# A change to a kernel

A Trainium2 kernel in raw Bass. Each change is traced through the code before it is run; then its result is given, and at the end why.

## The inputs

From the reference program:

~~~python
kernel_name = 'mk_dlrm_tower_d1_rec_r8_b34b01'
~~~

The reference program's inputs, by name, type and shape:

~~~text
r_dense_t: float32 [2048, 256]
ids: int32 [2048, 26]
tbl_0: float32 [1000, 64]
tbl_1: float32 [1000, 64]
tbl_2: float32 [1000, 64]
tbl_3: float32 [125000, 64]
tbl_4: float32 [12500, 64]
tbl_5: float32 [12500, 64]
tbl_6: float32 [12500, 64]
tbl_7: float32 [1000, 64]
tbl_8: float32 [12500, 64]
tbl_9: float32 [12500, 64]
tbl_10: float32 [1000, 64]
tbl_11: float32 [125000, 64]
tbl_12: float32 [125000, 64]
tbl_13: float32 [12500, 64]
tbl_14: float32 [12500, 64]
tbl_15: float32 [1000, 64]
tbl_16: float32 [1250, 64]
tbl_17: float32 [12500, 64]
tbl_18: float32 [1000, 64]
tbl_19: float32 [1000, 64]
tbl_20: float32 [1250, 64]
tbl_21: float32 [1000, 64]
tbl_22: float32 [1000, 64]
tbl_23: float32 [1250, 64]
tbl_24: float32 [1000, 64]
tbl_25: float32 [1250, 64]
W_top1: float32 [768, 512]
b_top1: float32 [512]
W_top2: float32 [512, 256]
b_top2: float32 [256]
W_top3: float32 [256, 1]
L0_rec_Wd: float32 [128, 256]
L0_rec_gd: float32 [128]
L0_rec_bd: float32 [128]
L0_rec_Ws: float32 [128, 64]
L0_rec_gs: float32 [128]
L0_rec_bs: float32 [128]
L0_rec_Wsi: float32 [32, 26]
L0_rec_gsi: float32 [32]
L0_rec_bsi: float32 [32]
L0_rec_Wl: float32 [512, 528]
L0_rec_gl: float32 [512]
L0_rec_bl: float32 [512]
~~~

## The kernel

This version passes the check below. Parts that the changes do not touch are left out, as marked.

~~~python
from contextlib import ExitStack
import numpy as np
import concourse.bass as bass
from concourse import mybir
F32 = mybir.dt.float32
I32 = mybir.dt.int32
ALU = mybir.AluOpType
ACT = mybir.ActivationFunctionType
AX = mybir.AxisListType.X
EPS = 1e-5
VOCAB = [1000, 1000, 1000, 125000, 12500, 12500, 12500, 1000, 12500, 12500, 1000, 125000, 125000,
         12500, 12500, 1000, 1250, 12500, 1000, 1000, 1250, 1000, 1000, 1250, 1000, 1250]
B = 2048
NF = len(VOCAB)
D = 64
E = 128
NP = 32
DD = 256
ML = 512
USED = 384
H1, H2 = 512, 256
SQ = 4
ROWS = SQ * NF
GU = 8
SU = SQ * GU
UB = 4
SB = UB * SU
GB = UB * GU
NB = B // SB
NG = B // SQ
SLOTS = NP + 2
KC = 5
NK = 18
ZROW = NP * SLOTS
PACK = 384
ZPAD = 3 + NP * (SLOTS + 1)
COL_SUM, COL_ONE, COL_ONES = 31, 63, 64
def pair_at(p, k):
    row, slot = divmod(p * SLOTS + 2 + p + k, SLOTS)
    if row >= NP or slot < 2 or slot - 2 == row:
        return None
    return max(row, slot - 2), min(row, slot - 2)
# ... lines 43 to 46 left out
        if pair is None or pair in taken:
# ... lines 48 to 56 left out
def dlrm_kernel(nc, a):
    scratch = nc.dram_tensor("products", (NB, 128, GB, SLOTS), F32, kind="Internal").ap()
    with ExitStack() as ctx:
        def sb(name, shape, dt=F32):
            return ctx.enter_context(nc.sbuf_tensor(name, shape, dt))
        def pb(name):
            return ctx.enter_context(nc.psum_tensor(name, [128, 512], F32))
        def sem(name):
            return ctx.enter_context(nc.semaphore(name))
        eye = sb("eye", [128, 128])
        centre = sb("centre", [128, 128])
        masks = sb("masks", [128, 3, KC, 128])
        row_base = sb("row_base", [ROWS, 1])
        last_one = sb("last_one", [ROWS, D + 1])
        ws = sb("ws", [E, D])
        gs_bs = sb("gs_bs", [E, 2])
        wc = sb("wc", [E, D])
        wc_gs = sb("wc_gs", [E, D + 1])
        wy = sb("wy", [D + 1, E])
        gram = sb("gram", [128, 128])
        wsi = sb("wsi", [ROWS, SQ, NP])
        wsi_sum = sb("wsi_sum", [ROWS, SQ])
        wsi_c = sb("wsi_c", [ROWS, SQ, NP])
        wd = sb("wd", [128, 2, E])
        gd_b = sb("gd_b", [128, E])
# ... lines 82 to 101 left out
        prod = sb("prod", [ROWS, GU, D])
        var_e = sb("var_e", [ROWS, GU])
        var_g = sb("var_g", [ROWS, GU])
        sd_e = sb("sd_e", [ROWS, GU])
        rs_e = sb("rs_e", [ROWS, GU])
        rows_n = sb("rows_n", [ROWS, GU, D])
        ut = sb("ut", [D + 1, GU, SQ * NP])
        y_sq = sb("y_sq", [E, SU, NP])
        y_sum = sb("y_sum", [E, SU])
        y_sd = sb("y_sd", [E, SU])
        y_rs = sb("y_rs", [E, SU])
        feat = sb("feat", [E, UB, SU, SLOTS])
        zs = sb("zs", [128, 2, GU, SLOTS])
# ... lines 115 to 123 left out
        x_full = sb("x_full", [128, E])
# ... lines 125 to 135 left out
        eps_col = sb("eps_col", [128, 1])
        p_t, p_q, p_u, p_z, p_a, p_b = (pb(n) for n in ("p_t", "p_q", "p_u", "p_z", "p_a", "p_b"))
        p_y = ctx.enter_context(nc.psum_tensor("p_y", [128, 1024], F32))
# ... lines 139 to 142 left out
        first_in = sem("first_in")
        x_weights_in = sem("x_weights_in")
# ... lines 145 to 152 left out
        prepared = sem("prepared")
# ... lines 154 to 166 left out
        var_ready = sem("var_ready")
        sd_ready = sem("sd_ready")
        rs_ready = sem("rs_ready")
        rows_ready = sem("rows_ready")
        u_done = sem("u_done")
        ut_ready = sem("ut_ready")
        y_done = sem("y_done")
        sq_ready = sem("sq_ready")
        y_summed = sem("y_summed")
        y_sd_ready = sem("y_sd_ready")
        y_rs_ready = sem("y_rs_ready")
        y_ready = sem("y_ready")
        z_done = sem("z_done")
# ... lines 180 to 183 left out
        dt_ready = sem("dt_ready")
        x_done = sem("x_done")
# ... lines 186 to 188 left out
        x_ready = sem("x_ready")
        xt_done = sem("xt_done")
        xt_ready = sem("xt_ready")
# ... lines 192 to 212 left out
        out_stored = sem("out_stored")
        def after(eng, semaphore, count):
            if not isinstance(count, int) or count > 0:
                eng.wait_ge(semaphore, count)
        def stages(n):
            return n < NB, 1 <= n <= NB, 2 <= n
        def iterations(eng, body, peel=False):
            body(0, 0)
            body(1, 1)
            with eng.Fori(2, NB - 1 if peel else NB) as i:
                body(i, 2)
            if peel:
                body(NB - 1, NB - 1)
            body(NB, NB)
            body(NB + 1, NB + 1)
        def present(n, j):
            units, layer, _ = stages(n)
            return units, (layer if j < 1 else units), (layer if j < 2 else units)
        N_FIRST, N_X, N_TOP = 5, 3, 10
        block = ctx.enter_context(nc.Block())
        @block.sync
        def _(sp):
            sp.dma_start(ids[:], a["ids"].rearrange("(t g s) f -> g t (s f)", g=128, s=SQ)).then_inc(ids_in, 16)
            sp.dma_start(eye[:], a["eye"]).then_inc(eye_in, 16)
            sp.dma_start(row_base[:], a["row_base"]).then_inc(eye_in, 16)
            sp.dma_start(ws[:], a["Ws"]).then_inc(first_in, 16)
            sp.dma_start(centre[:], a["centre"]).then_inc(first_in, 16)
            sp.dma_start(gs_bs[:], a["gs_bs"]).then_inc(first_in, 16)
            sp.dma_start(wsi[:], a["Wsi_blocks"]).then_inc(first_in, 16)
            sp.dma_start(last_one[:], a["last_one"]).then_inc(first_in, 16)
            dense = a["dense"].rearrange("(n g s) d -> n s g d", g=GB, s=SQ)
            def load_dense(i):
                for s in range(SQ):
                    sp.dma_start(dense_x[32 * s:32 * s + 32, :], dense[i, s]).then_inc(dense_x_in, 16)
            def body(i, n):
                units, layer, top = stages(n)
                if n == 0:
                    load_dense(0)
                    sp.dma_start(wd[:], a["WdT"].rearrange("(c p) e -> p c e", p=128)).then_inc(x_weights_in, 16)
                    sp.dma_start(gd_b[:], a["gd_rows"]).then_inc(x_weights_in, 16)
                    sp.dma_start(bd_b[:], a["bd_rows"]).then_inc(x_weights_in, 16)
                    sp.dma_start(w1z[:], a["W1"][0:USED, :].rearrange("(c p) m -> p c m", p=128)).then_inc(top_weights_in, 16)
                    sp.dma_start(gl_bl[:], a["gl_bl"]).then_inc(top_weights_in, 16)
                    sp.dma_start(b1[:], a["b1"]).then_inc(top_weights_in, 16)
                    sp.dma_start(pair_gb[:], a["pair_gb"]).then_inc(top_weights_in, 16)
                    sp.dma_start(masks[:], a["masks"]).then_inc(top_weights_in, 16)
                    sp.dma_start(wl[:], a["Wl_rows"].rearrange("(c p) m -> p c m", p=128)).then_inc(top_weights_in, 16)
                    sp.dma_start(w1[:, 3:5, :], a["W1"][ML:ML + DD, :].rearrange("(c p) m -> p c m", p=128)
                                 ).then_inc(top_weights_in, 16)
                    sp.dma_start(w2[:], a["W2"].rearrange("(c p) m -> p c m", p=128)).then_inc(top_weights_in, 16)
                    sp.dma_start(b2[:], a["b2"]).then_inc(top_weights_in, 16)
                    sp.dma_start(w3[:], a["W3"]).then_inc(top_weights_in, 16)
                for j in range(UB):
                    if j == 2 and n < NB - 1:
                        sp.wait_ge(dt_put, i + 1)
                        load_dense(i + 1)
                    if present(n, j)[2]:
                        of, quarter = (i - 1 if j < 2 else i), (j - 2) % UB
                        sp.wait_ge(zs_ready, UB * i + j - 1)
                        sp.dma_start(scratch[of, :, GU * quarter:GU * quarter + GU, :],
                                     zs[:, j % 2]).then_inc(z_stored[j % 2], 16)
                    if j == 1 and layer:
                        for m in range(2):
                            sp.wait_ge(z_stored[m], 32 * i)
                        sp.sem_inc(read_begun, 1)
                        for s in range(SQ):
                            sp.dma_start(plain[32 * s:32 * s + 32],
                                         scratch[i - 1, 32 * s:32 * s + 32, :, :].rearrange("p g c -> g p c")
                                         ).then_inc(zb_in, 16)
            iterations(sp, body, peel=True)
            sp.wait_ge(out_ready, NB)
            sp.dma_start(a["out"].rearrange("(a b) c -> a (b c)", a=1),
                         y_row[:].rearrange("p n g s -> p (n g s)")).then_inc(out_stored, 16)
            sp.wait_ge(out_stored, 16)
        @block.gpsimd
        def _(pool):
            def body(i):
                for j in range(UB):
                    pool.wait_ge(index_ready, UB * i + j + 1)
                    pool.sem_inc(gather_begun, 1)
                    for g in range(GU):
                        pool.indirect_dma_start(
                            out=rows[:, j, g, :], out_offset=None, in_=a["table"],
                            in_offset=bass.IndirectOffsetOnAxis(ap=index_now[:, j, g:g + 1], axis=0),
                        ).then_inc(gathered[j], 16)
            body(0)
            with pool.Fori(1, NB) as i:
                body(i)
        @block.tensor
        def _(pe):
            pe.wait_ge(eye_in, 32)
            pe.wait_ge(ids_float, 1)
            for t in range(4):
                last = nc.tensor.transpose(p_a[0:ROWS, 128 * t:128 * t + 128], ids_f[:, t, :], eye[:])
            last.then_inc(ids_turned, 1)
            pe.wait_ge(first_in, 16 * N_FIRST)
            nc.tensor.matmul(p_b[:, 0:D], centre[:], ws[:], start=True, stop=True).then_inc(wc_done, 1)
            pe.wait_ge(wc_ready, 2)
            nc.tensor.transpose(p_t[0:D + 1, 0:E], wc_gs[:], eye[:])
            nc.tensor.matmul(p_q[0:D, 0:D], wc[:], wc[:], start=True, stop=True)
            nc.tensor.matmul(p_q[D:2 * D, 0:D], wc[:], wc[:], start=True, stop=True).then_inc(wy_done, 1)
            pe.wait_ge(wsi_ready, 1)
            nc.tensor.matmul(p_u[0:D + 1, 0:SQ * NP], last_one[:], wsi_c[:].rearrange("r s p -> r (s p)"),
                             start=True, stop=True).then_inc(u_const_done, 1)
            pe.wait_ge(units_ready, 1)
            def body(i, n):
                units, layer, top = stages(n)
                for j in range(UB):
                    k = UB * i + j
                    now, lag1, lag2 = present(n, j)
                    if now:
                        pe.wait_ge(gathered[j], 16 * GU * (i + 1))
                        after(pe, et_ready, k)
                        for m in range(GU // 2):
# ... lines 327 to 331 left out
                        after(pe, zt_ready, i - 1)
                        pe.wait_ge(dense_x_in, 64 * (i + 1))
                        for c in range(2):
                            last = nc.tensor.transpose(p_a[:, 128 * c:128 * c + 128],
                                                       dense_x[:, 128 * c:128 * c + 128], eye[:])
                        last.then_inc(dt_put, 1)
                    if lag1:
                        pe.wait_ge(rows_ready, k)
                        after(pe, ut_ready, 2 * (k - 1))
                        for g in range(GU // 2):
                            for h in range(2):
                                last = nc.tensor.matmul(p_u[D * h:D * h + D, 128 * g:128 * g + 128],
                                                        rows_n[:, GU // 2 * h + g, :],
                                                        wsi_c[:].rearrange("r s p -> r (s p)"), start=True, stop=True)
                        last.then_inc(u_done, 1)
# ... lines 347 to 353 left out
                    if j == 0 and top:
                        pe.wait_ge(z_hat_ready, i - 1)
                        for c in range(3):
                            last = nc.tensor.transpose(p_b[:, 128 * c:128 * c + 128],
                                                       z_hat[:, 128 * c:128 * c + 128], eye[:])
                        last.then_inc(hz_done, 1)
                    if j == 2 and units:
                        pe.wait_ge(x_ready, i + 1)
                        nc.tensor.transpose(p_a[:, 128:256], x_full[:], eye[:]).then_inc(xt_done, 1)
                    if j == 3 and top:
                        pe.wait_ge(h2_ready, 2 * (i - 1))
                        for c in range(2):
                            last = nc.tensor.matmul(p_b[0:1, 256:384], w3[:, c:c + 1], h2[:, c, :],
                                                    start=c == 0, stop=c == 1)
                        last.then_inc(out_done, 1)
                    if j == 3 and layer:
# ... lines 370 to 372 left out
                        if units:
                            pe.wait_ge(xt_ready, i + 1)
                        for k4 in range(16):
                            q = k4 % 4
# ... lines 377 to 379 left out
                        pe.wait_ge(sum_put, i)
                        after(pe, out_ready, i - 1)
                        for q, products in enumerate((skew[:, :, 16], skew[:, :, 17], plain[:, :, 1], plain[:, :, 0])):
                            last = nc.tensor.matmul(p_b[32 * q:32 * q + 32, PACK:PACK + 128], products, eye[:],
                                                    start=True, stop=True)
                        last.then_inc(pack_done, 1)
                    if lag1:
                        after(pe, y_ready, k - 1)
                        for h in range(2):
                            pe.wait_ge(ut_ready, 2 * k - 1 + h)
                            last = nc.tensor.matmul(p_y[:, 512 * h:512 * h + 512], wy[:],
                                                    ut[:, 4 * h:4 * h + 4, :].rearrange("d g c -> d (g c)"),
                                                    start=True, stop=True)
                        last.then_inc(y_done, 1)
                    if j == 0 and units:
                        pe.wait_ge(dt_ready, 2 * (i + 1))
                        pe.wait_ge(x_weights_in, 16 * N_X)
                        for c in range(2):
                            last = nc.tensor.matmul(p_a[:, 0:E], dt[:, c, :], wd[:, c, :], start=c == 0, stop=c == 1)
                        last.then_inc(x_done, 1)
                    if lag2:
                        pe.wait_ge(y_ready, k - 1)
                        pe.wait_ge(xt_ready, i if j < 2 else i + 1)
                        after(pe, zs_ready, k - 2)
                        for g in range(GU):
                            for s in range(SQ):
                                f = feat[:, (j - 2) % UB, SQ * g + s, :]
                                last = nc.tensor.matmul(p_z[32 * s:32 * s + 32, SLOTS * g:SLOTS * g + SLOTS],
                                                        f[:, 2:SLOTS], f, start=True, stop=True)
                        last.then_inc(z_done, 1)
                    if n == 0 and j == 2:
                        pe.wait_ge(top_weights_in, 16 * N_TOP)
                        for m in range(4):
                            for c in range(3):
                                last = nc.tensor.matmul(p_b[:, 128 + m:129 + m], w1z[:, c, 128 * m:128 * m + 128],
                                                        gl_bl[:, 1, c:c + 1], start=c == 0, stop=c == 2)
                        last.then_inc(bl_done, 1)
# ... lines 417 to 421 left out
                    if j == 1 and top:
                        pe.wait_ge(dt_ready, 2 * (i - 1))
                        pe.wait_ge(hz_ready, i - 1)
                        for m in range(4):
# ... lines 426 to 447 left out
        def _(act):
            act.wait_ge(units_ready, 1)
            def body(i, n):
                units, layer, top = stages(n)
                for j in range(UB):
                    k = UB * i + j
                    now, lag1, lag2 = present(n, j)
                    if j == 3 and top:
                        act.wait_ge(h2_done, i - 1)
                        after(act, out_done, i - 2)
                        for m in range(2):
                            nc.scalar.activation(h2[:, m, :], p_b[:, 128 * m:128 * m + 128], ACT.Relu,
                                                 bias=b2[:, m:m + 1]).then_inc(h2_ready, 1)
                    if now:
                        act.wait_ge(et_put, k + 1)
                        after(act, q_done, k)
                        nc.scalar.copy(et[:].rearrange("d m r -> d (m r)"), p_t[:, 0:ROWS * GU // 2]).then_inc(et_ready, 1)
                    if j == 0 and top:
                        act.wait_ge(l_var_ready, i - 1)
                        nc.scalar.activation(l_sd[:], l_mv[:, 1:2], ACT.Sqrt, bias=eps_col[:]).then_inc(l_sd_ready, 1)
                    if j == 1 and layer:
                        act.wait_ge(y_summed, k - 1)
                        nc.scalar.activation(y_sd[:], y_sum[:], ACT.Sqrt, bias=eps_col[:], scale=1.0 / NP).then_inc(y_sd_ready, 1)
                    if lag1:
                        act.wait_ge(u_done, k)
                        after(act, y_done, k - 1)
                        for h in range(2):
                            nc.scalar.copy(ut[0:D, GU // 2 * h:GU // 2 * (h + 1), :].rearrange("d g c -> d (g c)"),
                                           p_u[D * h:D * h + D, :]).then_inc(ut_ready, 1)
                    if j == 0 and units:
                        act.wait_ge(dt_put, i + 1)
                        after(act, x_done, i)
                        nc.scalar.copy(dt[:].rearrange("d c b -> d (c b)"), p_a[:, 0:DD]).then_inc(dt_ready, 1)
                        nc.scalar.copy(dt_all[:, i].rearrange("d c b -> d (c b)"), p_a[:, 0:DD]).then_inc(dt_ready, 1)
                    if j == 0 and top:
                        act.wait_ge(hz_done, i - 1)
                        nc.scalar.copy(hz[:].rearrange("d c b -> d (c b)"), p_b[:, 0:USED]).then_inc(hz_ready, 1)
                    if j == 2 and units:
                        act.wait_ge(xt_done, i + 1)
                        after(act, z_done, UB * i)
                        nc.scalar.copy(feat[:].rearrange("e u (g s) c -> e c s (u g)", s=SQ)[:, 0],
                                       p_a[:, 128:256].rearrange("e (s g) -> e s g", s=SQ)).then_inc(xt_ready, 1)
                    if j == 2 and top:
                        act.wait_ge(h1_done, i - 1)
                        after(act, h2_done, i - 2)
                        for m in range(4):
                            nc.scalar.activation(h1[:, m, :], p_b[:, 128 * m:128 * m + 128], ACT.Relu,
                                                 bias=b1z[:, m:m + 1]).then_inc(h1_ready, 1)
                    if j == 3 and top:
                        act.wait_ge(out_done, i - 1)
                        nc.scalar.copy(y_row[:, i - 2, :, :].rearrange("p g s -> p s g"),
                                       p_b[0:1, 256:384].rearrange("p (s g) -> p s g", s=SQ)).then_inc(out_ready, 1)
                    if now:
                        act.wait_ge(var_ready, k + 1)
                        nc.scalar.activation(sd_e[:], var_g[:], ACT.Sqrt).then_inc(sd_ready, 1)
                    if j == 1 and units:
                        act.wait_ge(x_var_ready, i + 1)
                        nc.scalar.activation(x_sd[:], x_mv[:, 1:2], ACT.Sqrt, bias=eps_col[:]).then_inc(x_sd_ready, 1)
                    if j == 3 and layer:
                        act.wait_ge(zt_done, i)
                        after(act, l_done, i - 1)
                        nc.scalar.copy(zt[:, 0:4, :].rearrange("r c b -> r (c b)"), p_a[:]).then_inc(zt_ready, 1)
                    if lag1:
                        act.wait_ge(y_done, k)
                        after(act, y_summed, k - 1)
                        nc.scalar.activation(y_sq[:].rearrange("e b p -> e (b p)"), p_y[:], ACT.Square).then_inc(sq_ready, 1)
                    if lag2:
                        act.wait_ge(z_done, k - 1)
                        after(act, z_stored[j % 2], 16 * (2 * i + (j - 2) // 2))
                        nc.scalar.copy(zs[:, j % 2].rearrange("r g c -> r (g c)"), p_z[:, 0:GU * SLOTS]).then_inc(zs_ready, 1)
                    if lag1 and j > 0:
                        act.wait_ge(y_summed, k)
                        nc.scalar.activation(y_sd[:], y_sum[:], ACT.Sqrt, bias=eps_col[:], scale=1.0 / NP).then_inc(y_sd_ready, 1)
                    if n == 1 and j == 3:
                        act.wait_ge(top_ready, 1)
            iterations(act, body)
        @block.vector
        def _(dve):
            dve.wait_ge(ids_in, 16)
            nc.vector.tensor_copy(ids_f[:], ids[:]).then_inc(ids_float, 1)
            nc.vector.memset(index[:, NG:], 0).then_inc(prepared, 1)
            nc.vector.memset(eps_col[:], EPS).then_inc(prepared, 1)
            nc.vector.memset(gram[:], 0.0).then_inc(prepared, 1)
            dve.wait_ge(ids_turned, 1)
            nc.vector.tensor_scalar(index[:, 0:NG], p_a[0:ROWS, :], row_base[:], None, ALU.add).then_inc(prepared, 1)
            dve.wait_ge(prepared, 4)
            for j in range(UB):
                nc.vector.tensor_copy(index_now[:, j, :], index[:, GU * j:GU * j + GU]).then_inc(index_ready, 1)
            dve.wait_ge(wc_done, 1)
            nc.vector.tensor_copy(wc[:], p_b[:, 0:D]).then_inc(wc_ready, 1)
            nc.vector.tensor_copy(wc_gs[:, D:D + 1], gs_bs[:, 1:2]).then_inc(prepared, 1)
            dve.wait_ge(prepared, 5)
            nc.vector.tensor_scalar(wc_gs[:, 0:D], p_b[:, 0:D], gs_bs[:, 0:1], None, ALU.mult).then_inc(wc_ready, 1)
            nc.vector.tensor_reduce(wsi_sum[:], wsi[:], AX, ALU.add).then_inc(prepared, 1)
            dve.wait_ge(prepared, 6)
            nc.vector.scalar_tensor_tensor(out=wsi_c[:], in0=wsi_sum[:].unsqueeze(2).to_broadcast([ROWS, SQ, NP]),
                                           scalar=-1.0 / NP, in1=wsi[:], op0=ALU.mult, op1=ALU.add).then_inc(wsi_ready, 1)
            nc.vector.memset(feat[:, :, :, 1], 1.0).then_inc(prepared, 1)
            nc.vector.memset(zb[:], 0.0).then_inc(prepared, 1)
            dve.wait_ge(wy_done, 1)
            nc.vector.tensor_copy(wy[:], p_t[0:D + 1, 0:E]).then_inc(prepared, 1)
            for h in range(2):
                nc.vector.tensor_scalar(gram[D * h:D * h + D, D * h:D * h + D], p_q[D * h:D * h + D, 0:D], 1.0 / E,
                                        None, ALU.mult).then_inc(prepared, 1)
            dve.wait_ge(u_const_done, 1)
            nc.vector.tensor_copy(ut[D:D + 1, :, :], p_u[D:D + 1, 0:SQ * NP].unsqueeze(1).to_broadcast([1, GU, SQ * NP])
                                  ).then_inc(prepared, 1)
            dve.wait_ge(prepared, 12)
            nc.vector.sem_inc(units_ready, 1)
            def prepare_layers(part):
                if part == 0:
                    dve.wait_ge(top_weights_in, 16 * N_TOP)
                    for c in range(3):
                        nc.vector.tensor_scalar(w1[:, c, :], w1z[:, c, :], gl_bl[:, 0, c:c + 1], None, ALU.mult
                                                ).then_inc(prepared, 1)
                    for n, (u, v) in enumerate(((0, 1), (0, 3), (1, 2), (2, 3))):
                        nc.vector.tensor_tensor(pair_x[:, n, :], pair_gb[:, u, :], pair_gb[:, v, :], ALU.mult
                                                ).then_inc(prepared, 1)
                elif part == 1:
                    dve.wait_ge(prepared, 19)
                    for c in range(KC):
                        nc.vector.tensor_scalar(fold[:, c, :], masks[:, 0, c, :], pair_x[:, 1, c:c + 1], None, ALU.mult
                                                ).then_inc(prepared, 1)
                    for c in range(KC):
                        nc.vector.tensor_scalar(wk[:, c, :], wl[:, c, :], pair_x[:, 0, c:c + 1], None, ALU.mult
                                                ).then_inc(prepared, 1)
                elif part == 2:
                    for m in (1, 2):
                        dve.wait_ge(prepared, 24 + KC * m)
                        for c in range(KC):
                            nc.vector.scalar_tensor_tensor(
                                out=fold[:, c, :], in0=masks[:, m, c, :], scalar=pair_x[:, m + 1, c:c + 1],
                                in1=fold[:, c, :], op0=ALU.mult, op1=ALU.add).then_inc(prepared, 1)
                    dve.wait_ge(bl_done, 1)
                    nc.vector.tensor_tensor(b1z[:], p_b[:, 128:132], b1[:], ALU.add).then_inc(prepared, 1)
                    nc.vector.memset(skew[:, NP - 1:NP, 17], 1.0).then_inc(prepared, 1)
                    dve.wait_ge(prepared, 41)
                    nc.vector.sem_inc(fold_ready, 1)
                else:
                    dve.wait_ge(fold_done, 1)
                    nc.vector.tensor_tensor(wk[:, KC - 1, :], wk[:, KC - 1, :], p_b[:], ALU.add).then_inc(top_ready, 1)
            def body(i, n):
                units, layer, top = stages(n)
                for j in range(UB):
                    k = UB * i + j
                    now, lag1, _ = present(n, j)
                    if j == 0 and top:
                        dve.wait_ge(l_done, i - 1)
                        nc.vector.bn_stats(l_stat[:], p_b[:]).then_inc(l_stat_ready, 1)
                        dve.wait_ge(top_weights_in, 16 * N_TOP)
                        dve.wait_ge(l_stat_ready, i - 1)
                        nc.vector.bn_aggr(l_mv[:], l_stat[:]).then_inc(l_var_ready, 1)
                        dve.wait_ge(l_sd_ready, i - 1)
                        nc.vector.reciprocal(l_rs[:], l_sd[:]).then_inc(l_rs_ready, 1)
                        dve.wait_ge(l_rs_ready, i - 1)
                        nc.vector.tensor_scalar(z_hat[:], p_b[:, 0:USED], l_mv[:, 0:1], l_rs[:], ALU.subtract, ALU.mult
                                                ).then_inc(z_hat_ready, 1)
                    if now:
                        dve.wait_ge(q_done, k + 1)
                        nc.vector.tensor_tensor(prod[:].rearrange("r g d -> r (g d)"), p_q[0:ROWS, :],
                                                rows[:, j, :, :].rearrange("r g d -> r (g d)"), ALU.mult).then_inc(q_used, 1)
                        dve.wait_ge(q_used, k + 1)
                        nc.vector.tensor_reduce(var_e[:], prod[:], AX, ALU.add).then_inc(var_summed, 1)
                        dve.wait_ge(var_summed, k + 1)
                        nc.vector.tensor_scalar(var_g[:], var_e[:], 0.0, EPS, ALU.max, ALU.add).then_inc(var_ready, 1)
                        dve.wait_ge(sd_ready, k + 1)
                        nc.vector.reciprocal(rs_e[:], sd_e[:]).then_inc(rs_ready, 1)
                        dve.wait_ge(rs_ready, k + 1)
                        after(dve, u_done, k)
                        nc.vector.tensor_tensor(rows_n[:], rows[:, j, :, :], rs_e[:].unsqueeze(2).to_broadcast([ROWS, GU, D]),
                                                ALU.mult).then_inc(rows_ready, 1)
                        nc.vector.tensor_copy(index_now[:, j, :], index[:, bass.ds(GU * (k + UB), GU)]).then_inc(index_ready, 1)
                    if j == 1 and units:
                        dve.wait_ge(x_done, i + 1)
                        nc.vector.bn_stats(x_stat[:], p_a[:, 0:E]).then_inc(x_chain, 1)
                        dve.wait_ge(x_weights_in, 16 * N_X)
                        dve.wait_ge(x_chain, 4 * i + 1)
                        nc.vector.bn_aggr(x_mv[:], x_stat[:]).then_inc(x_var_ready, 1)
# ... lines 626 to 630 left out
                        dve.wait_ge(x_chain, 4 * i + 3)
                        nc.vector.tensor_tensor(x_g[:], x_hat[:], gd_b[:], ALU.mult).then_inc(x_chain, 1)
                        dve.wait_ge(x_chain, 4 * i + 4)
                        nc.vector.tensor_tensor(x_full[:], x_g[:], bd_b[:], ALU.add).then_inc(x_ready, 1)
# ... lines 635 to 655 left out
_TABLES = [f"tbl_{f}" for f in range(NF)]
def kernel(**inputs):
# ... lines 658 to 673 left out
        if q < NP:
            masks[0, n, COL_ONES + p] = 1.0
            masks[1, n, COL_ONES + q] = 1.0
            masks[2, n, COL_ONE] = float(E)
        else:
            masks[1, n, COL_SUM] = 1.0
    last_one = np.zeros((ROWS, D + 1), np.float32)
    last_one[:, D] = 1.0
    base = np.concatenate([[0], np.cumsum(VOCAB)[:-1]]).astype(np.float32)
    def cols(v):
        return v.reshape(-1, 128).T
    arrays = {
        "ids": x["ids"],
        "table": np.concatenate([x[t] for t in _TABLES]),
# ... lines 688 to 700 left out
        "b2": cols(x["b_top2"]),
        "W3": x["W_top3"].reshape(2, 128).T,
        "eye": np.eye(128, dtype=np.float32),
        "centre": (np.eye(E) - 1.0 / E).astype(np.float32),
        "masks": masks.reshape(3, KC, 128, 128).transpose(2, 0, 1, 3),
        "last_one": last_one,
        "row_base": np.tile(base, SQ).reshape(ROWS, 1),
    }
    arrays = {k: np.ascontiguousarray(v) for k, v in arrays.items()}
    nc = _bacc.Bacc("TRN2", target_bir_lowering=False, num_devices=1)
    a = {k: nc.dram_tensor(f"in_{k}", v.shape, mybir.dt.from_np(v.dtype), kind="ExternalInput").ap()
         for k, v in arrays.items()}
    a["out"] = nc.dram_tensor("out_y", (B, 1), F32, kind="ExternalOutput").ap()
# ... lines 714 to 717 left out
~~~

## The check

Each version is built for the chip and then run in the instruction-level simulator with its race detector on. The run must end, and the outputs must be finite and agree with the reference within bounds. A version can fail by a data race, a semaphore race, a deadlock, NaN or inf, wrong values, a read of memory that it has not written, or a refusal by the build. The simulator fills memory that was never written with NaN and refuses most reads of bytes that still belong to an earlier tile. The race detector takes semaphore waits and drains, with what follows from them, as order. Queue order serves between TensorE's matmuls and transposes, except in the row-tile case below; on another engine it does not order a compute instruction's write after an earlier compute instruction's read, whatever the distance. It also counts as data races, when nothing orders them, two engines on one PSUM bank and 32-partition quadrant, reads included; two matmuls from different row tiles of one tiling mode into one bank and quadrant; and two Pool instructions in which different Q7 cores both read or both write the same 16 partitions, the cores being counted from each operand's start partition. A wait on an engine's compute instruction covers its earlier compute instructions. Most reads of SBUF or PSUM bytes last written under another tensor's name are refused, padding included.

## Change 1, to the kernel above

~~~diff
--- before.py
+++ after.py
@@ -3,6 +3,7 @@
 import concourse.bass as bass
 from concourse import mybir
 F32 = mybir.dt.float32
+F32R = mybir.dt.float32r
 I32 = mybir.dt.int32
 ALU = mybir.AluOpType
 ACT = mybir.ActivationFunctionType
@@ -67,12 +68,14 @@
         centre = sb("centre", [128, 128])
         masks = sb("masks", [128, 3, KC, 128])
         row_base = sb("row_base", [ROWS, 1])
-        last_one = sb("last_one", [ROWS, D + 1])
+        last_one = sb("last_one", [ROWS, D + 3])
+        part_rows = sb("part_rows", [D + 3, 4])
         ws = sb("ws", [E, D])
         gs_bs = sb("gs_bs", [E, 2])
         wc = sb("wc", [E, D])
-        wc_gs = sb("wc_gs", [E, D + 1])
-        wy = sb("wy", [D + 1, E])
+        wc_gs = sb("wc_gs", [E, D + 3])
+        wy_high = sb("wy_high", [2 * D, E], F32R)
+        wy_low = sb("wy_low", [D + 3, E], F32R)
         gram = sb("gram", [128, 128])
         wsi = sb("wsi", [ROWS, SQ, NP])
         wsi_sum = sb("wsi_sum", [ROWS, SQ])
@@ -105,7 +108,10 @@
         sd_e = sb("sd_e", [ROWS, GU])
         rs_e = sb("rs_e", [ROWS, GU])
         rows_n = sb("rows_n", [ROWS, GU, D])
-        ut = sb("ut", [D + 1, GU, SQ * NP])
+        ut = sb("ut", [2 * D, GU, SQ * NP], F32R)
+        ut_high = sb("ut_high", [D + 3, GU, SQ * NP], F32R)
+        high = sb("high", [128, 128], F32R)
+        low = sb("low", [128, 128])
         y_sq = sb("y_sq", [E, SU, NP])
         y_sum = sb("y_sum", [E, SU])
         y_sd = sb("y_sd", [E, SU])
@@ -170,6 +176,8 @@
         rows_ready = sem("rows_ready")
         u_done = sem("u_done")
         ut_ready = sem("ut_ready")
+        high_ready = sem("high_ready")
+        low_ready = sem("low_ready")
         y_done = sem("y_done")
         sq_ready = sem("sq_ready")
         y_summed = sem("y_summed")
@@ -228,7 +236,7 @@
         def present(n, j):
             units, layer, _ = stages(n)
             return units, (layer if j < 1 else units), (layer if j < 2 else units)
-        N_FIRST, N_X, N_TOP = 5, 3, 10
+        N_FIRST, N_X, N_TOP = 6, 3, 10
         block = ctx.enter_context(nc.Block())
         @block.sync
         def _(sp):
@@ -240,6 +248,7 @@
             sp.dma_start(gs_bs[:], a["gs_bs"]).then_inc(first_in, 16)
             sp.dma_start(wsi[:], a["Wsi_blocks"]).then_inc(first_in, 16)
             sp.dma_start(last_one[:], a["last_one"]).then_inc(first_in, 16)
+            sp.dma_start(part_rows[:], a["part_rows"]).then_inc(first_in, 16)
             dense = a["dense"].rearrange("(n g s) d -> n s g d", g=GB, s=SQ)
             def load_dense(i):
                 for s in range(SQ):
@@ -308,11 +317,11 @@
             pe.wait_ge(first_in, 16 * N_FIRST)
             nc.tensor.matmul(p_b[:, 0:D], centre[:], ws[:], start=True, stop=True).then_inc(wc_done, 1)
             pe.wait_ge(wc_ready, 2)
-            nc.tensor.transpose(p_t[0:D + 1, 0:E], wc_gs[:], eye[:])
+            nc.tensor.transpose(p_t[0:D + 3, 0:E], wc_gs[:], eye[:])
             nc.tensor.matmul(p_q[0:D, 0:D], wc[:], wc[:], start=True, stop=True)
             nc.tensor.matmul(p_q[D:2 * D, 0:D], wc[:], wc[:], start=True, stop=True).then_inc(wy_done, 1)
             pe.wait_ge(wsi_ready, 1)
-            nc.tensor.matmul(p_u[0:D + 1, 0:SQ * NP], last_one[:], wsi_c[:].rearrange("r s p -> r (s p)"),
+            nc.tensor.matmul(p_u[0:D + 3, 0:SQ * NP], last_one[:], wsi_c[:].rearrange("r s p -> r (s p)"),
                              start=True, stop=True).then_inc(u_const_done, 1)
             pe.wait_ge(units_ready, 1)
             def body(i, n):
@@ -335,9 +344,12 @@
                             last = nc.tensor.transpose(p_a[:, 128 * c:128 * c + 128],
                                                        dense_x[:, 128 * c:128 * c + 128], eye[:])
                         last.then_inc(dt_put, 1)
+                    if j == 2 and units:
+                        pe.wait_ge(x_ready, i + 1)
+                        nc.tensor.transpose(p_a[:, 128:256], x_full[:], eye[:]).then_inc(xt_done, 1)
                     if lag1:
                         pe.wait_ge(rows_ready, k)
-                        after(pe, ut_ready, 2 * (k - 1))
+                        after(pe, low_ready, 2 * (k - 1))
                         for g in range(GU // 2):
                             for h in range(2):
                                 last = nc.tensor.matmul(p_u[D * h:D * h + D, 128 * g:128 * g + 128],
@@ -357,9 +369,6 @@
                             last = nc.tensor.transpose(p_b[:, 128 * c:128 * c + 128],
                                                        z_hat[:, 128 * c:128 * c + 128], eye[:])
                         last.then_inc(hz_done, 1)
-                    if j == 2 and units:
-                        pe.wait_ge(x_ready, i + 1)
-                        nc.tensor.transpose(p_a[:, 128:256], x_full[:], eye[:]).then_inc(xt_done, 1)
                     if j == 3 and top:
                         pe.wait_ge(h2_ready, 2 * (i - 1))
                         for c in range(2):
@@ -383,20 +392,6 @@
                             last = nc.tensor.matmul(p_b[32 * q:32 * q + 32, PACK:PACK + 128], products, eye[:],
                                                     start=True, stop=True)
                         last.then_inc(pack_done, 1)
-                    if lag1:
-                        after(pe, y_ready, k - 1)
-                        for h in range(2):
-                            pe.wait_ge(ut_ready, 2 * k - 1 + h)
-                            last = nc.tensor.matmul(p_y[:, 512 * h:512 * h + 512], wy[:],
-                                                    ut[:, 4 * h:4 * h + 4, :].rearrange("d g c -> d (g c)"),
-                                                    start=True, stop=True)
-                        last.then_inc(y_done, 1)
-                    if j == 0 and units:
-                        pe.wait_ge(dt_ready, 2 * (i + 1))
-                        pe.wait_ge(x_weights_in, 16 * N_X)
-                        for c in range(2):
-                            last = nc.tensor.matmul(p_a[:, 0:E], dt[:, c, :], wd[:, c, :], start=c == 0, stop=c == 1)
-                        last.then_inc(x_done, 1)
                     if lag2:
                         pe.wait_ge(y_ready, k - 1)
                         pe.wait_ge(xt_ready, i if j < 2 else i + 1)
@@ -407,6 +402,25 @@
                                 last = nc.tensor.matmul(p_z[32 * s:32 * s + 32, SLOTS * g:SLOTS * g + SLOTS],
                                                         f[:, 2:SLOTS], f, start=True, stop=True)
                         last.then_inc(z_done, 1)
+                    if lag1:
+                        after(pe, y_ready, k - 1)
+                        for h in range(2):
+                            half = slice(GU // 2 * h, GU // 2 * (h + 1))
+                            pe.wait_ge(low_ready, 2 * k - 1 + h)
+                            nc.tensor.matmul(p_y[:, 512 * h:512 * h + 512], wy_high[:],
+                                             ut[:, half, :].rearrange("d g c -> d (g c)"), start=True, stop=False)
+                            if h == 0:
+                                pe.wait_ge(high_ready, k)
+                            last = nc.tensor.matmul(p_y[:, 512 * h:512 * h + 512], wy_low[:],
+                                                    ut_high[:, half, :].rearrange("d g c -> d (g c)"),
+                                                    start=False, stop=True)
+                        last.then_inc(y_done, 1)
+                    if j == 0 and units:
+                        pe.wait_ge(dt_ready, 2 * (i + 1))
+                        pe.wait_ge(x_weights_in, 16 * N_X)
+                        for c in range(2):
+                            last = nc.tensor.matmul(p_a[:, 0:E], dt[:, c, :], wd[:, c, :], start=c == 0, stop=c == 1)
+                        last.then_inc(x_done, 1)
                     if n == 0 and j == 2:
                         pe.wait_ge(top_weights_in, 16 * N_TOP)
                         for m in range(4):
@@ -462,18 +476,25 @@
                         act.wait_ge(et_put, k + 1)
                         after(act, q_done, k)
                         nc.scalar.copy(et[:].rearrange("d m r -> d (m r)"), p_t[:, 0:ROWS * GU // 2]).then_inc(et_ready, 1)
+                    if j == 2 and units:
+                        act.wait_ge(xt_done, i + 1)
+                        after(act, z_done, UB * i)
+                        nc.scalar.copy(feat[:].rearrange("e u (g s) c -> e c s (u g)", s=SQ)[:, 0],
+                                       p_a[:, 128:256].rearrange("e (s g) -> e s g", s=SQ)).then_inc(xt_ready, 1)
                     if j == 0 and top:
                         act.wait_ge(l_var_ready, i - 1)
                         nc.scalar.activation(l_sd[:], l_mv[:, 1:2], ACT.Sqrt, bias=eps_col[:]).then_inc(l_sd_ready, 1)
-                    if j == 1 and layer:
-                        act.wait_ge(y_summed, k - 1)
-                        nc.scalar.activation(y_sd[:], y_sum[:], ACT.Sqrt, bias=eps_col[:], scale=1.0 / NP).then_inc(y_sd_ready, 1)
                     if lag1:
                         act.wait_ge(u_done, k)
                         after(act, y_done, k - 1)
                         for h in range(2):
                             nc.scalar.copy(ut[0:D, GU // 2 * h:GU // 2 * (h + 1), :].rearrange("d g c -> d (g c)"),
                                            p_u[D * h:D * h + D, :]).then_inc(ut_ready, 1)
+                        act.wait_ge(ut_ready, 2 * k)
+                        nc.scalar.copy(ut_high[0:D], ut[0:D].bitcast(F32)).then_inc(high_ready, 1)
+                    if j == 1 and layer:
+                        act.wait_ge(y_summed, k - 1)
+                        nc.scalar.activation(y_sd[:], y_sum[:], ACT.Sqrt, bias=eps_col[:], scale=1.0 / NP).then_inc(y_sd_ready, 1)
                     if j == 0 and units:
                         act.wait_ge(dt_put, i + 1)
                         after(act, x_done, i)
@@ -482,11 +503,6 @@
                     if j == 0 and top:
                         act.wait_ge(hz_done, i - 1)
                         nc.scalar.copy(hz[:].rearrange("d c b -> d (c b)"), p_b[:, 0:USED]).then_inc(hz_ready, 1)
-                    if j == 2 and units:
-                        act.wait_ge(xt_done, i + 1)
-                        after(act, z_done, UB * i)
-                        nc.scalar.copy(feat[:].rearrange("e u (g s) c -> e c s (u g)", s=SQ)[:, 0],
-                                       p_a[:, 128:256].rearrange("e (s g) -> e s g", s=SQ)).then_inc(xt_ready, 1)
                     if j == 2 and top:
                         act.wait_ge(h1_done, i - 1)
                         after(act, h2_done, i - 2)
@@ -535,7 +551,7 @@
                 nc.vector.tensor_copy(index_now[:, j, :], index[:, GU * j:GU * j + GU]).then_inc(index_ready, 1)
             dve.wait_ge(wc_done, 1)
             nc.vector.tensor_copy(wc[:], p_b[:, 0:D]).then_inc(wc_ready, 1)
-            nc.vector.tensor_copy(wc_gs[:, D:D + 1], gs_bs[:, 1:2]).then_inc(prepared, 1)
+            nc.vector.tensor_copy(wc_gs[:, D:D + 3], gs_bs[:, 1:2].to_broadcast([E, 3])).then_inc(prepared, 1)
             dve.wait_ge(prepared, 5)
             nc.vector.tensor_scalar(wc_gs[:, 0:D], p_b[:, 0:D], gs_bs[:, 0:1], None, ALU.mult).then_inc(wc_ready, 1)
             nc.vector.tensor_reduce(wsi_sum[:], wsi[:], AX, ALU.add).then_inc(prepared, 1)
@@ -545,14 +561,31 @@
             nc.vector.memset(feat[:, :, :, 1], 1.0).then_inc(prepared, 1)
             nc.vector.memset(zb[:], 0.0).then_inc(prepared, 1)
             dve.wait_ge(wy_done, 1)
-            nc.vector.tensor_copy(wy[:], p_t[0:D + 1, 0:E]).then_inc(prepared, 1)
             for h in range(2):
+                nc.vector.tensor_copy(wy_high[D * h:D * h + D, :], p_t[0:D, 0:E]).then_inc(prepared, 1)
                 nc.vector.tensor_scalar(gram[D * h:D * h + D, D * h:D * h + D], p_q[D * h:D * h + D, 0:D], 1.0 / E,
                                         None, ALU.mult).then_inc(prepared, 1)
+            dve.wait_ge(prepared, 12)
+            nc.vector.tensor_tensor(wy_low[0:D, :], p_t[0:D, 0:E], wy_high[0:D, :].bitcast(F32), ALU.subtract
+                                    ).then_inc(prepared, 1)
             dve.wait_ge(u_const_done, 1)
-            nc.vector.tensor_copy(ut[D:D + 1, :, :], p_u[D:D + 1, 0:SQ * NP].unsqueeze(1).to_broadcast([1, GU, SQ * NP])
-                                  ).then_inc(prepared, 1)
-            dve.wait_ge(prepared, 12)
+            for n, (source, rows_out) in enumerate(((p_t[D:D + 3, 0:E], wy_low[D:D + 3, :]),
+                                                    (p_u[D:D + 3, 0:SQ * NP], ut_high[D:D + 3, 0, :]))):
+                nc.vector.tensor_copy(high[D:D + 3, :], source).then_inc(prepared, 1)
+                dve.wait_ge(prepared, 14 + 4 * n)
+                nc.vector.tensor_tensor(low[D:D + 3, :], source, high[D:D + 3, :].bitcast(F32), ALU.subtract
+                                        ).then_inc(prepared, 1)
+                dve.wait_ge(prepared, 15 + 4 * n)
+                nc.vector.tensor_scalar(low[D:D + 3, :], low[D:D + 3, :], part_rows[D:D + 3, 2 * n + 1:2 * n + 2], None,
+                                        ALU.mult).then_inc(prepared, 1)
+                dve.wait_ge(prepared, 16 + 4 * n)
+                nc.vector.scalar_tensor_tensor(out=rows_out, in0=high[D:D + 3, :].bitcast(F32),
+                                               scalar=part_rows[D:D + 3, 2 * n:2 * n + 1], in1=low[D:D + 3, :],
+                                               op0=ALU.mult, op1=ALU.add).then_inc(prepared, 1)
+            dve.wait_ge(prepared, 21)
+            nc.vector.tensor_copy(ut_high[D:D + 3, 1:GU, :], ut_high[D:D + 3, 0, :].bitcast(F32).unsqueeze(1)
+                                  .to_broadcast([3, GU - 1, SQ * NP])).then_inc(prepared, 1)
+            dve.wait_ge(prepared, 22)
             nc.vector.sem_inc(units_ready, 1)
             def prepare_layers(part):
                 if part == 0:
@@ -564,7 +597,7 @@
                         nc.vector.tensor_tensor(pair_x[:, n, :], pair_gb[:, u, :], pair_gb[:, v, :], ALU.mult
                                                 ).then_inc(prepared, 1)
                 elif part == 1:
-                    dve.wait_ge(prepared, 19)
+                    dve.wait_ge(prepared, 29)
                     for c in range(KC):
                         nc.vector.tensor_scalar(fold[:, c, :], masks[:, 0, c, :], pair_x[:, 1, c:c + 1], None, ALU.mult
                                                 ).then_inc(prepared, 1)
@@ -573,7 +606,7 @@
                                                 ).then_inc(prepared, 1)
                 elif part == 2:
                     for m in (1, 2):
-                        dve.wait_ge(prepared, 24 + KC * m)
+                        dve.wait_ge(prepared, 34 + KC * m)
                         for c in range(KC):
                             nc.vector.scalar_tensor_tensor(
                                 out=fold[:, c, :], in0=masks[:, m, c, :], scalar=pair_x[:, m + 1, c:c + 1],
@@ -581,7 +614,7 @@
                     dve.wait_ge(bl_done, 1)
                     nc.vector.tensor_tensor(b1z[:], p_b[:, 128:132], b1[:], ALU.add).then_inc(prepared, 1)
                     nc.vector.memset(skew[:, NP - 1:NP, 17], 1.0).then_inc(prepared, 1)
-                    dve.wait_ge(prepared, 41)
+                    dve.wait_ge(prepared, 51)
                     nc.vector.sem_inc(fold_ready, 1)
                 else:
                     dve.wait_ge(fold_done, 1)
@@ -602,6 +635,15 @@
                         dve.wait_ge(l_rs_ready, i - 1)
                         nc.vector.tensor_scalar(z_hat[:], p_b[:, 0:USED], l_mv[:, 0:1], l_rs[:], ALU.subtract, ALU.mult
                                                 ).then_inc(z_hat_ready, 1)
+                    if lag1:
+                        for h in range(2):
+                            half = slice(GU // 2 * h, GU // 2 * (h + 1))
+                            dve.wait_ge(ut_ready, 2 * k - 1 + h)
+                            after(dve, y_done, k - 1)
+                            nc.vector.tensor_tensor(ut[D:2 * D, half, :].rearrange("d g c -> d (g c)"),
+                                                    p_u[D * h:D * h + D, :],
+                                                    ut[0:D, half, :].rearrange("d g c -> d (g c)").bitcast(F32),
+                                                    ALU.subtract).then_inc(low_ready, 1)
                     if now:
                         dve.wait_ge(q_done, k + 1)
                         nc.vector.tensor_tensor(prod[:].rearrange("r g d -> r (g d)"), p_q[0:ROWS, :],
@@ -677,8 +719,10 @@
             masks[2, n, COL_ONE] = float(E)
         else:
             masks[1, n, COL_SUM] = 1.0
-    last_one = np.zeros((ROWS, D + 1), np.float32)
-    last_one[:, D] = 1.0
+    last_one = np.zeros((ROWS, D + 3), np.float32)
+    last_one[:, D:] = 1.0
+    part_rows = np.zeros((D + 3, 4), np.float32)
+    part_rows[D:] = [[1, 0, 1, 0], [1, 0, 0, 1], [0, 1, 1, 0]]
     base = np.concatenate([[0], np.cumsum(VOCAB)[:-1]]).astype(np.float32)
     def cols(v):
         return v.reshape(-1, 128).T
@@ -704,6 +748,7 @@
         "centre": (np.eye(E) - 1.0 / E).astype(np.float32),
         "masks": masks.reshape(3, KC, 128, 128).transpose(2, 0, 1, 3),
         "last_one": last_one,
+        "part_rows": part_rows,
         "row_base": np.tile(base, SQ).reshape(ROWS, 1),
     }
     arrays = {k: np.ascontiguousarray(v) for k, v in arrays.items()}
~~~

### Trace

**Step 1, hunks in order.**
- F32R alias.
- `last_one` widens to 67 columns. New: `part_rows` [67,4], `wy_high` [128,128], `wy_low` [67,128]. `wc_gs` has 67 columns, and `wy` is gone.
- `ut` becomes [128,8,128]. New: `ut_high` [67,8,128], `high` and `low` [128,128].
- Semaphores `high_ready` and `low_ready`.
- `N_FIRST` 5 to 6, with one more load.
- PE set-up: transpose and constant matmul to 67 rows in `p_t` and `p_u`.
- PE body: x transpose moved ahead of the u block, whose guard becomes `low_ready`; the y block, now four matmuls, and the `x_done` block follow z.
- ACT: the `feat` copy moves up, `ut_high` copy added, the j == 1 `y_sd` moves below the `ut` copies.
- DVE set-up: high/low splits, `prepared` renumbered. DVE body: low half of `ut` written from `p_u`.
- Host: `last_one`, `part_rows`.

**Step 2, load count.** `first_in` is raised by `ws`, `centre`, `gs_bs`, `wsi`, `last_one` and `part_rows`: 6 × 16 = 96 = `16 * N_FIRST`. PE waits 96 before `wc_done`, DVE waits `wc_done`, so the later DVE read of `part_rows` is covered. Closed.

**Step 3, does `prepared` still count correctly?** Three memsets and `index` give 4; the `wc_gs` copy 5; the reduce 6; two memsets 8. The h loop gives `wy_high` 9, gram 10, `wy_high` 11, gram 12, and `wait_ge(prepared, 12)` agrees. `wy_low` makes 13. At n = 0: `high` 14, wait 14; `low` 15, wait 15; scaled `low` 16, wait 16; combined row 17. At n = 1: 18, 19, 20, 21 with waits 18, 19, 20. Then wait 21, broadcast copy 22, wait 22. `prepare_layers`: 22 + 3 + 4 = 29; fold 34, wk 39 = 34 + 5; 44 = 34 + 10; 49; `b1z` 50, `skew` 51. Every constant matches.

**Step 4, is each reuse of `high` and `low` ordered?** Both buffers serve n = 0 and n = 1 on rows 64 to 66. The end of n = 0 is `nc.vector.scalar_tensor_tensor(out=rows_out, in0=high[D:D + 3, :].bitcast(F32), ... in1=low[D:D + 3, :], ...)`, whose completion brings `prepared` to 17. The last wait ahead of it is `wait_ge(prepared, 16 + 4 * n)`, that is 16. The next DVE instruction is n = 1's `nc.vector.tensor_copy(high[D:D + 3, :], source)`.

No wait stands between them: `wait_ge(u_const_done, 1)` is before the loop, and the first wait in n = 1 is for 18, after the copy. So a write of `high` rows 64 to 66 follows a read of the same bytes on VectorE with queue order alone. The check states that queue order on an engine other than TensorE does not order a compute instruction's write after an earlier compute instruction's read. The Trainium skill's VectorE page calls the automatic DRAIN a start gap and not a data-visibility fence, and no explicit drain is written here. The copy reads `p_u`, which does not involve `rows_out`, and no other wait is written between the two. This is an unordered pair in straight-line set-up code.

For `low`: n = 1's subtract comes after wait 18, and a wait on an engine's compute instruction covers its earlier compute instructions, so 17 is covered. Only `high` is exposed. The n = 0 subtract's read of `high` (15) is covered by wait 15.

**Step 5, the other set-up accesses.** `wy_low[0:D]` reads `wy_high[0:D]` after wait 12. `wy_low` rows 64 to 66 come from n = 0, `ut_high` rows 64 to 66 from n = 1 and the copy after wait 21. All 67 rows of both exist before PE passes `units_ready`. `wc_gs` columns 64 to 66 come from the broadcast. Every new DVE instruction has at most one PSUM tensor input, which the PSUM page requires. The constant rows combine as high·high + high·low + low·high, from `[1,0,1,0]`, `[1,0,0,1]`, `[0,1,1,0]`: weight rows high, high, low and u rows high, low, high. The algebra holds.

**Step 6, the body's `p_u` bank.** ACT copies `p_u[0:64]` (h = 0), raising `ut_ready` to 2k − 1; DVE then reads `p_u[0:64]` while ACT reads `p_u[64:128]`. The quadrants differ, 0 and 1 against 2 and 3, so the bank rule is met. For h = 1 DVE waits 2k, after ACT's second copy. For k = 1, PE's guard `after(pe, low_ready, 0)` is empty; for k = 2 it waits 2, both DVE reads done. DVE's read of `p_u` is the last use, since each `low_ready` follows its `ut_ready`.

**Step 7, the body's `ut` and `ut_high`.** ACT waits `y_done` k − 1 before writing `ut[0:D]`, and `ut_high` follows in that block after `ut_ready` 2k. DVE waits `y_done` k − 1 before `ut[D:2*D]`. PE reads `ut` at `low_ready` 2k − 1 + h and `ut_high` at `high_ready` k. `high_ready` rises once per unit. DVE reads of `ut[0:D]` finish before `low_ready`, which precedes `y_done`, which ACT awaits. Ordered. The product is wy_high·(high + low) + wy_low·high, a normal split.

**Step 8, can the moved blocks lock?** At i = 0, j = 2: the x transpose waits `x_ready` 1, made in DVE's j = 1 block, whose square root ACT gives in j = 1. ACT's moved `feat` copy waits `z_done` 4i; at i = 1 that is 4, given by z at k = 5, one trip earlier. At k = 5, PE's z waits `y_ready` 4, from the preceding units, before issuing y for unit 5, so it does not need its own successor. ACT's `y_sd` at j == 1 waits `y_summed` k − 1, after the `ut` copies; DVE's low work waits for those copies and for `y_done` k − 1. Part of the `y_summed` chain lies in the left-out DVE lines, so this rests on the printed waits, where no cycle appears.

**Step 9, forecast.** The loop logic and the counts look sound. The set-up reuse of `high` is met first and on every schedule, because no semaphore can come between n = 0's last read and n = 1's first write. The expected report is a data race on `high`. The residual chance of passing is that the detector finds an order not visible here.

Verdict before the run: it fails with a data race (chance of passing: 6 in 100).

### Result

The version failed with a data race.

~~~text
RaceCondition: Single-core race (core 0)
WRITE(high) without proper synchronization with prior op READ(high) which is DVE instruction #25, but this WRITE is only synchronized with DVE instructions through #24.
Prior Instruction I-1965 : DVE TensorScalarPtr wait:S[prepared]>=16 out=[dt.float32r@wy_low_set+8192:[[128, 3], [1, 128]]] in=[dt.float32@high_set+8192:[[128, 3], [1, 128]], dt.float32@part_rows_set+256:[[4, 3], [1, 1]], dt.float32@low_set+8192:[[128, 3], [1, 128]]] op0=AluOpType.mult reverse0=False op1=AluOpType.add reverse1=False apply_transpose=False is_tensor_scalar_addr=False is_scalar_tensor_tensor=True is_tensor_tensor_scan=False negate_second_output=False  update:S[prepared]++1
Current Instruction I-1966 : DVE TensorCopy out=[dt.float32r@high_set+8192:[[128, 3], [1, 128]]] in=[dt.float32@p_u_set+32768:[[512, 3], [1, 128]]]  update:S[prepared]++1
~~~

## Trying a fix

Step 4 found this fault: I-1965, the n = 0 combine, is DVE #25 and raises `prepared` to 17. I-1966 overwrites `high` with order only through #24. The repair here supplies a wait for 17 before n = 1's copy; no second such reuse shows in the printed set-up.

~~~diff
--- before.py
+++ after.py
@@ -572,4 +572,5 @@
             for n, (source, rows_out) in enumerate(((p_t[D:D + 3, 0:E], wy_low[D:D + 3, :]),
                                                     (p_u[D:D + 3, 0:SQ * NP], ut_high[D:D + 3, 0, :]))):
+                dve.wait_ge(prepared, 13 + 4 * n)
                 nc.vector.tensor_copy(high[D:D + 3, :], source).then_inc(prepared, 1)
                 dve.wait_ge(prepared, 14 + 4 * n)
~~~

The wait asks for 13 at n = 0, already reached once `wy_low[0:D]` is written, and for 17 at n = 1, reached when the combine that reads `high` finishes. Neither target depends on the copy it guards, and no increment is added, so every later count stands. The remaining risk is a fault that the early stop hid, in the loop's moved blocks or in the split's accuracy; the printed guards of `ut`, `ut_high` and `p_u` look complete. Chance of passing: 84 in 100.

The patched version passed the check.

The run confirms the wait for 17, and the moved blocks and the split's accuracy pass too; it was not run on a chip. The patch cures the fault and keeps the change whole. Its n = 0 form, the wait for 13, orders slightly more than needed: the first copy into `high` does not use `wy_low[0:D]`. The printed code shows no other place to mend.

## Why change 1 failed

The deciding rule is the check's: queue order on an engine other than TensorE does not order a compute instruction's write after an earlier compute instruction's read. Before the change nothing here needed such order, because set-up had no scratch tensor that it wrote twice: it filled `wy` and row `D` of `ut` with one copy each.

Chip harm is unclear and not run. The hazard that the Trainium skill's VectorE page measures is a stale same-engine read after a write. Here the write comes after the read, in a queue that is strict FIFO, so damage looks unlikely.

The trace in hindsight. Step 4 decided it.

Step 5 is false in one claim: "All 67 rows of both exist before PE passes `units_ready`". Set-up fills all of `wy_low`, but only rows 64 to 66 of `ut_high`; rows 0 to 63 come from ACT's `nc.scalar.copy(ut_high[0:D], ...)` in the body, which PE awaits through `high_ready`.

Step 8 says that `z_done` 4 is given by z at k = 5, "one trip earlier". With k = 4i + j, k = 5 is i = 1, j = 1, the same trip as the `feat` copy at j = 2, and one unit before it. The order holds all the same.

The counts 22, 29, 39, 44 and 51 recompute correctly. Step 8 rested partly on left-out DVE lines. The patched version keeps the moved blocks and the counts, so the doubt of step 8 ends there for the simulator.

To carry over. Where a compute instruction on an engine other than TensorE rewrites bytes that an earlier compute instruction of that engine reads, check that a semaphore wait or a drain, or what follows from one, orders the two, since under this check queue order alone does not. A loop that reuses a scratch tensor makes such a pair of the last reader of one trip and the first writer of the next.
